# A change to a kernel

A Trainium2 kernel in raw Bass. Each change is traced through the code before it is run; then its result is given, and at the end why.

## The inputs

From the reference program:

~~~python
kernel_name = 'mk_conv_preact_d4_conv_nchw8_r4_adc212'
~~~

The reference program's inputs, by name, type and shape:

~~~text
x: float32 [2, 8, 256, 256]
L0_conv_w1: float32 [8, 256, 1024]
L0_conv_b1: float32 [8, 1024]
L0_conv_w2: float32 [8, 1024, 256]
L0_conv_b2: float32 [8, 256]
L1_conv_weight: float32 [8, 8, 3, 3]
L1_conv_bias: float32 [8]
L2_conv_w1: float32 [8, 256, 1024]
L2_conv_b1: float32 [8, 1024]
L2_conv_w2: float32 [8, 1024, 256]
L2_conv_b2: float32 [8, 256]
L3_conv_w1: float32 [8, 256, 1024]
L3_conv_b1: float32 [8, 1024]
L3_conv_w2: float32 [8, 1024, 256]
L3_conv_b2: float32 [8, 256]
~~~

## The kernel

This version passes the check below. Parts that the changes do not touch are left out, as marked.

~~~python
from contextlib import ExitStack
import concourse.bass as bass
import concourse.mybir as mybir
F32 = mybir.dt.float32
F32R = mybir.dt.float32r
ALU = mybir.AluOpType
ACT = mybir.ActivationFunctionType
AX = mybir.AxisListType
B, C, N, D, H = 2, 8, 256, 256, 1024
PART = 128
DC = D // PART
NC = N // PART
TOK = B * N
HT = H // PART
NPAIR = C // 2
LAYERS = 3
BCOLS = C * HT + C * DC
GN_EPS = 1e-5
RING = 4
KS = 3
ROWS = PART // C
OUTR = ROWS - (KS - 1)
NBLK = -(-D // OUTR)
LASTROW = D + 2 - ROWS
NP = N + 2
DP = D + 2
TILES = -(-NBLK // 2)
CRING = 3
GROUPS = [(-(-PART // OUTR), 6), (16, 8), (NBLK - 1, TILES - 1), (NBLK, TILES - 1)]
STORED = [end for end, tile in GROUPS]
def pieces_back():
    pieces = []
    for k in range(NBLK):
        d, end = OUTR * k, min(OUTR * (k + 1), D)
        j = d - LASTROW + 1 if k == NBLK - 1 else 1
        while d < end:
            c = d // PART
            n = min(end, (c + 1) * PART) - d
            if k not in STORED and pieces and n == OUTR and pieces[-1][3] == OUTR and pieces[-1][4] == c:
                k0, blocks, j0, nj, c, p0 = pieces.pop()
                pieces.append((k0, blocks + 1, j0, nj, c, p0))
            else:
                pieces.append((k, 1, j, n, c, d % PART))
            d, j = d + n, j + n
    return pieces
HALVED = (C - 1, C)
def units(E):
    return 2 * HT if isinstance(E, int) and E in HALVED else HT
def slots(E, layer=None):
    return HT * (E + sum(E > h for h in HALVED)) if isinstance(E, int) else HT * E + (2 * HT if layer else 0)
def evicts(E, layer=None):
    return DC * (E + sum(E > h for h in HALVED)) if isinstance(E, int) else DC * E + (2 * DC if layer else 0)
ONE_BATCH = {7: 0, 8: 1, 9: 0, 10: 1}
def batches(J):
    return (ONE_BATCH[J],) if isinstance(J, int) and J in ONE_BATCH else tuple(range(B))
def jobs_weighed(J, late):
    return B * J - sum(J > j for j in ONE_BATCH) if isinstance(J, int) else B * J - (len(ONE_BATCH) if late else 0)
USUAL = dict(sums=0, aggregate=1, mean=3, deviate=3, variance=5, eps=6, scale=7)
def jobs_of(P, ee, f):
    if not isinstance(P, int):
        if f == 0:
            return [(2 * P + ee, USUAL, 2 * P - 2 if ee else 2 * P + 2, P - 1 if ee else NPAIR)]
        return [] if ee else [(P + 7, USUAL, 2 * (P - NPAIR * f) + 2, NPAIR)]
    E = 2 * P + ee
    if E == 0:
        return [(1, dict(sums=4, aggregate=5, mean=6, deviate=6, variance=7), 2, NPAIR)]
    if E == 1:
        return [(1, dict(eps=0, scale=1), 2, NPAIR)]
    if E == 7:
        return [(6, USUAL, 4, 2),
                (7, dict(sums=10, aggregate=11, mean=12, deviate=12, variance=13, eps=13, scale=14), 6, 3)]
    if E == 8:
        return [(10, dict(sums=4, aggregate=4, mean=6, deviate=6, variance=7, eps=7, scale=7), 0, NPAIR),
                (11, dict(sums=9, aggregate=10, mean=12, deviate=12, variance=14, eps=14, scale=15), 2, NPAIR)]
    if P >= 5 and ee == 0 and P + 1 < LAYERS * NPAIR:
        return [(P + 7, USUAL, (2 * P + 2) % C, NPAIR)]
    return []
# ... lines 78 to 81 left out
def known(value):
    return value if isinstance(value, int) else -1
def norms_of(P, ee, f):
    E = 2 * P + ee
    if isinstance(P, int) and E in HALVED:
        return {} if E == C - 1 else {7: (E, 1, 10), 10: (E + 1, 0, 9), 12: (E + 1, 1, 10)}
    if isinstance(P, int) and E == LAYERS * C - 1:
        return {}
    if ee and f == 0 and not isinstance(P, int):
        J = 2 * P
    else:
        J = job_for(P + 1 if ee else P, f)
    return {2: (E + 1, 0, J), 4: (E + 1, 1, J)}
def split_at(P, ee, t):
    E = 2 * P + ee
    if isinstance(P, int):
        if E == LAYERS * C - 1:
            return None
        if E == C:
            return t - 6 if 6 <= t < 14 else None
    return t if t < HT else None
def build(nc, x, w1, b1, w2, b2, cw, cb, out):
    x1_dram = nc.dram_tensor("x1_scratch", (C, DP, TOK), F32, kind="Internal").ap()
    x2_dram = nc.dram_tensor("x2_scratch", (B, NBLK, ROWS, C, N), F32, kind="Internal").ap()
    with ExitStack() as ctx:
        def sb(name, shape, dt=F32, where=ctx):
            return where.enter_context(nc.sbuf_tensor(name, shape, dt))
        def bank(name):
            return ctx.enter_context(nc.psum_tensor(name, [PART, 512], F32))
        def sem(name):
            return ctx.enter_context(nc.semaphore(name))
        XT = sb("XT", [PART, DC, B, C, N])
        with ExitStack() as use:
            W1raw = sb("W1raw", [PART, DC, H], F32, use)
            W2raw = sb("W2raw", [PART, HT, D], F32, use)
        with ExitStack() as use:
            Ch = sb("Ch", [PART, CRING, 2, NP], F32R, use)
            Cl = sb("Cl", [PART, CRING, 2, NP], F32R, use)
        sb("W_region", [PART, DC * H + HT * D])
# ... lines 121 to 124 left out
        XN = sb("XN", [PART, B, DC, N])
# ... lines 126 to 132 left out
        BT = sb("BT", [PART, LAYERS * BCOLS])
        BN = sb("BN", [PART, B, 2, 6])
        MV = sb("MV", [PART, B, 2])
        MEAN = sb("MEAN", [PART, B])
        DM = sb("DM", [PART, B])
        Q = sb("Q", [PART, B])
        VE = sb("VE", [PART, B])
        RS = sb("RS", [PART, B])
        ST = sb("ST", [PART, NPAIR + 1, 2 * B])
        CST = sb("CST", [PART, 2 * B])
# ... lines 143 to 154 left out
        BAND = sb("BAND", [PART, KS, C, ROWS], F32R)
        CN = sb("CN", [PART, 2, 2, NP])
        with ExitStack() as use:
            NAT = sb("NAT", [PART, NPAIR, B, 2, NC, D], F32, use)
        with ExitStack() as use:
            XFIN = sb("XFIN", [PART, 2, DC, B, N], F32, use)
            OUTT = sb("OUTT", [PART, B, NC, D], F32, use)
        XC = sb("XC", [PART, B, NBLK, NP])
        HR = sb("HR", [PART, 2, TOK])
        Hh = sb("Hh", [PART, RING, TOK], F32R)
        Hl = sb("Hl", [PART, RING, TOK], F32R)
        G1 = [bank(f"G1_{i}") for i in range(2)]
        ACC = [[bank(f"ACC_{i}_{m}") for m in range(DC)] for i in range(2)]
        STAT = bank("STAT")
        TR = bank("TR")
        ROT = [ACC[1][0], ACC[1][1], ACC[0][0], ACC[0][1]]
# ... lines 171 to 176 left out
        q_done, var_mm, ve_done, rs_done, st_done = (sem("q_done"), sem("var_mm"), sem("ve_done"), sem("rs_done"),
                                                     sem("st_done"))
        whi, wlo = sem("whi"), sem("wlo")
        xn_done, xhi, xlo = sem("xn_done"), sem("xhi"), sem("xlo")
        g1_done, gelu_done, hhi, hlo, g2_done = (sem("g1_done"), sem("gelu_done"), sem("hhi"), sem("hlo"),
                                                 sem("g2_done"))
        evicted = sem("evicted")
# ... lines 184 to 191 left out
        x2_in = [sem(f"x2_in{b}") for b in range(B)]
# ... lines 193 to 195 left out
        def wait(eng, s, value):
            if not isinstance(value, int) or value > 0:
                eng.wait_ge(s, value)
        def acc(E, ee, b):
            return ACC[(ee + b) % 2]
        def batch_of(E, t):
            return t // HT if units(E) > HT else None
        def width(b):
            return TOK if b is None else N
        def evacuated(i):
            return (in_evac_dve, i // 2 - 2) if i % 2 == 0 else (in_evac_act, i // 2 + 3)
        @block.sync
        def _(sp):
# ... lines 209 to 212 left out
            def load_w1(f, e, E):
                wait(sp, wlo, 8 * E - 4)
                sp.dma_start(W1raw[:], w1[f][e].rearrange("(c p) h -> p c h", p=PART)).then_inc(w1_in, 16)
            def load_w2(f, e, E):
                wait(sp, wlo, 8 * E)
                sp.dma_start(W2raw[:], w2[f][e].rearrange("(t p) d -> p t d", p=PART)).then_inc(w2_in, 16)
# ... lines 219 to 276 left out
            def read_x2(b, n):
                sp.wait_ge(x2_out[b][n], 16 * (STORED[n] - (STORED[n - 1] if n else 0)))
                for k, blocks, j, nj, c, p0 in pieces_back():
                    if k < STORED[n] and (n == 0 or k >= STORED[n - 1]):
                        sp.dma_start(XT[p0:p0 + blocks * nj, c, b],
                                     x2_dram[b, k:k + blocks, j:j + nj].rearrange("k j o n -> k j (o n)")
                                     ).then_inc(x2_in[b], 16)
# ... lines 284 to 293 left out
            load_w1(1, 1, C + 1)
            load_w2(1, 1, C + 1)
# ... lines 296 to 353 left out
        def _(act):
            def x_evac(i):
                e, b = divmod(i, B)
                act.wait_ge(in_tr, i + 1)
                if i < 4:
                    act.wait_ge(bn_done, i + 1)
                src = ROT[i] if i < 4 else TR
                nc.scalar.activation(XT[:, :, b, e], src[:].rearrange("p (c n) -> p c n", c=DC), ACT.Copy
                                     ).then_inc(in_evac_act, 1)
            def w_hi(E, par, k, layer):
                if k < 4:
                    wait(act, w1_in, 16 * (E + 1))
                    wait(act, g1_done, slots(E - 1, layer))
                    c, hh = divmod(k, 2)
                    at = slice(hh * 512, hh * 512 + 512)
                    dst, src = W1h[:, par, c, at], W1raw[:, c, at]
                else:
                    wait(act, w2_in, 16 * (E + 1))
                    wait(act, g2_done, slots(E - 1, layer))
                    at = slice(2 * (k - 4), 2 * (k - 4) + 2)
                    dst, src = W2h[:, par, at], W2raw[:, at]
                nc.scalar.activation(dst, src, ACT.Copy).then_inc(whi, 1)
            def norm(E, par, e, b, J, layer):
                wait(act, st_done, J + 1)
                wait(act, xlo, 2 * E + b - 1)
                at = XT[:, :, b, e] if isinstance(e, int) else XT[:, :, b, bass.ds(e, 1)]
                nc.scalar.activation(XN[:, b], at, ACT.Identity, bias=ST[:, NPAIR, B + b:B + b + 1],
                                     scale=ST[:, NPAIR, b:b + 1]).then_inc(xn_done, 1)
                wait(act, xn_done, 2 * E + b + 1)
                wait(act, g1_done, slots(E - 1, layer))
                nc.scalar.activation(Xh[:, par, :, b], XN[:, b], ACT.Copy).then_inc(xhi, 1)
            def gelu(E, t, func, col, layer):
                s, n = slots(E, layer) + t, width(batch_of(E, t))
                wait(act, g1_done, s + 1)
                wait(act, hlo, s - 1)
                nc.scalar.activation(HR[:, t % 2, 0:n], G1[t % 2][:, 0:n], func, bias=BT[:, bass.ds(col, 1)]
                                     ).then_inc(gelu_done, 1)
                wait(act, gelu_done, s + 1)
                wait(act, g2_done, s - RING + 1)
                nc.scalar.activation(Hh[:, t % RING, 0:n], HR[:, t % 2, 0:n], ACT.Copy).then_inc(hhi, 1)
            def out_evac_step(E, b):
                n = E - 2 * C
                wait(act, out_tr, 2 * n + b + 1)
                wait(act, out_st[b], 16 * n)
                nc.scalar.activation(OUTT[:, b].rearrange("p c d -> p (c d)"), TR[:], ACT.Copy
                                     ).then_inc(out_evac, 1)
            def pair(P, f, func):
                for ee in range(2):
                    E, e = 2 * P + ee, 2 * (P - NPAIR * f) + ee
                    norms = norms_of(P, ee, f)
                    for t in range(units(E)):
                        gelu(E, t, func, BCOLS * f + HT * e + t % HT, f)
                        k = split_at(P, ee, t)
                        if k is not None:
                            w_hi(E + 1, 1 - ee, k, f)
                        if t in norms:
                            En, b, J = norms[t]
                            en = En % C if isinstance(En, int) else e + 1
                            norm(En, En % 2 if isinstance(En, int) else 1 - ee, en, b, J, f)
                        if known(E) == 0 and t in (0, 2):
                            x_evac(4 + t)
                        if known(E) == 1 and t % 2 == 0:
                            x_evac(8 + t)
                        if f == 2 and t in (5, 7):
                            if not isinstance(P, int) or E > 2 * C:
                                out_evac_step(E - 1, (t - 5) // 2)
            act.wait_ge(consts, 2)
            nc.scalar.activation(gelu_table[:], half[:], ACT.Gelu_apprx_tanh)
            for i in range(4):
# ... lines 423 to 433 left out
            pair(3, 0, ACT.Gelu_apprx_tanh)
            act.wait_ge(prep, 4 + KS)
            act.wait_ge(wlo, 8 * (C + 1))
            for q in range(B * TILES + 2):
                if q < B * TILES:
                    w = 1 if q % TILES == TILES - 1 else 2
                    wait(act, cn_done, q + 1)
                    wait(act, conv_mm, q - CRING + 1)
                    nc.scalar.activation(Ch[:, q % CRING, 0:w], CN[:, q % 2, 0:w], ACT.Copy).then_inc(chi, 1)
                if q >= 2:
# ... lines 444 to 446 left out
                    nc.scalar.activation(bank_q, bank_q, ACT.Identity, bias=conv_bias[:, 0:1],
                                         scale=conv_mean[:, 0:1]).then_inc(cscaled, 1)
                if q == 20:
                    norm(C, 0, 0, 0, 9, 1)
            pair(4, 1, ACT.Gelu_apprx_tanh)
            with act.Fori(5, 7) as P:
                pair(P, 1, ACT.Gelu_apprx_tanh)
            pair(7, 1, ACT.Gelu_apprx_tanh)
# ... lines 455 to 461 left out
        def _(dve):
            def x_evac(i):
                e, b = divmod(i, B)
                dve.wait_ge(in_tr, i + 1)
                nc.vector.tensor_copy(XT[:, :, b, e], TR[:].rearrange("p (c n) -> p c n", c=DC)
                                      ).then_inc(in_evac_dve, 1)
            def sums(J, e):
                for b in batches(J):
                    for i in range(2):
                        at = XT[:, :, b, e + i] if isinstance(e, int) else XT[:, :, b, bass.ds(e + i, 1)]
                        nc.vector.bn_stats(BN[:, b, i], at).then_inc(bn_done, 1)
            def sums_done(J, late=False):
                wait(dve, bn_done, 2 * (jobs_weighed(J, late) + len(batches(J))))
            def aggregate(J):
                for b in batches(J):
                    nc.vector.bn_aggr(MV[:, b], BN[:, b].rearrange("p i s -> p (i s)")).then_inc(mv_done, 1)
            def deviate(J):
                bs = batches(J)
                own = slice(bs[0], bs[-1] + 1)
                wait(dve, mean_mm, J + 1)
                nc.vector.tensor_copy(MEAN[:, own], STAT[:, own])
                nc.vector.tensor_tensor(DM[:, own], MV[:, own, 0], STAT[:, own], ALU.subtract).then_inc(dm_done, 1)
                wait(dve, dm_done, J + 1)
                for b in bs:
                    nc.vector.scalar_tensor_tensor(Q[:, b:b + 1], DM[:, b:b + 1], DM[:, b:b + 1], MV[:, b, 1:2],
                                                   ALU.mult, ALU.add).then_inc(q_done, 1)
            def add_eps(J):
                bs = batches(J)
                wait(dve, var_mm, J + 1)
                nc.vector.tensor_scalar(VE[:, bs[0]:bs[-1] + 1], STAT[:, B + bs[0]:B + bs[-1] + 1], GN_EPS, None,
                                        ALU.add).then_inc(ve_done, 1)
            def scale_shift(J, slot):
                bs = batches(J)
                own = slice(bs[0], bs[-1] + 1)
                wait(dve, rs_done, J + 1)
                at = slice(slot, slot + 1) if isinstance(slot, int) else bass.ds(slot, 1)
                nc.vector.tensor_copy(ST[:, at, own], RS[:, own].unsqueeze(1))
                nc.vector.scalar_tensor_tensor(ST[:, at, B + bs[0]:B + bs[-1] + 1], MEAN[:, own].unsqueeze(1), -1.0,
                                               RS[:, own].unsqueeze(1), ALU.mult, ALU.mult).then_inc(st_done, 1)
            def w_lo(E, par, k):
                wait(dve, whi, 8 * E + k + 1)
                if k < 4:
                    c, hh = divmod(k, 2)
                    at = slice(hh * 512, hh * 512 + 512)
                    dst, src, high = W1l[:, par, c, at], W1raw[:, c, at], W1h[:, par, c, at]
                else:
                    at = slice(2 * (k - 4), 2 * (k - 4) + 2)
                    dst, src, high = W2l[:, par, at], W2raw[:, at], W2h[:, par, at]
                nc.vector.tensor_tensor(dst, src, high.bitcast(F32), ALU.subtract).then_inc(wlo, 1)
            def x_lo(E, par, b):
                wait(dve, xhi, 2 * E + b + 1)
                nc.vector.tensor_tensor(Xl[:, par, :, b], XN[:, b], Xh[:, par, :, b].bitcast(F32), ALU.subtract
                                        ).then_inc(xlo, 1)
            def h_lo(E, t, layer):
                n = width(batch_of(E, t))
                wait(dve, hhi, slots(E, layer) + t + 1)
                nc.vector.tensor_tensor(Hl[:, t % RING, 0:n], HR[:, t % 2, 0:n],
                                        Hh[:, t % RING, 0:n].bitcast(F32), ALU.subtract).then_inc(hlo, 1)
            def evict(E, par, e, f, b=None):
                wait(dve, g2_done, slots(E, f) + (HT if b is None else (b + 1) * HT))
                if f == 2:
                    wait(dve, out_tr, 2 * (E - 2 * C) - 2)
                n = width(b)
                for m in range(DC):
                    bs = slice(0, B) if b is None else slice(b, b + 1)
                    at = XT[:, m, bs, e] if isinstance(e, int) else XT[:, m, bs, bass.ds(e, 1)]
                    dst = XFIN[:, par, m] if f == 2 else at
                    nc.vector.scalar_tensor_tensor(
                        dst, acc(E, par, b or 0)[m][:, 0:n].rearrange("p (b n) -> p b n", n=N),
                        BT[:, bass.ds(BCOLS * f + C * HT + DC * e + m, 1)],
                        at, ALU.add, ALU.add).then_inc(evicted, 1)
            def to_partitions(g, b):
                own = slice(g * PART // NPAIR, (g + 1) * PART // NPAIR)
                cols = slice(0, 2 * B) if b is None else slice(b, 2 * B, B)
                nc.vector.tensor_copy(CST[own, cols], ST[own, g, cols]).then_inc(cst_done, 1)
            def double_edges(b):
                dve.wait_ge(xc_in, 16 * 8 * (C - 1))
                dve.wait_ge(xc_last[b], 16 * 4)
                nc.vector.tensor_copy(XC[:, b, :, 0:1], XC[:, b, :, 1:2]).then_inc(pads, 1)
                nc.vector.tensor_copy(XC[:, b, :, NP - 1:NP], XC[:, b, :, N:N + 1]).then_inc(pads, 1)
            def pair(P, f):
                for ee in range(2):
                    E, e = 2 * P + ee, 2 * (P - NPAIR * f) + ee
                    jobs, norms = jobs_of(P, ee, f), norms_of(P, ee, f)
                    for t in range(units(E)):
                        for J, steps, src, slot in jobs:
                            if steps.get("aggregate") == t and steps["sums"] != t:
                                sums_done(J, f > 0)
                        if t == 2 and not (known(E) in (0, C)):
                            if known(E) == 2 * C:
                                evict(E - 1, 1 - ee, C - 1, 1)
                            elif known(E) == C + 1:
                                evict(C, 0, 0, 1, 1)
                            else:
                                evict(E - 1, 1 - ee, e - 1, f)
                        if t == HT + 2:
                            evict(E, ee, e, f, 0)
                        h_lo(E, t, f)
                        k = split_at(P, ee, t)
                        if k is not None:
                            w_lo(E + 1, 1 - ee, k)
                        for J, steps, src, slot in jobs:
                            if steps.get("sums") == t:
                                if known(E) == 0:
                                    for i in (7, 8):
                                        dve.wait_ge(*evacuated(i))
                                if known(E) == C:
                                    dve.wait_ge(x2_in[1], 16 * len(pieces_back()))
                                if known(J) == 7:
                                    dve.wait_ge(evicted, evicts(C) - DC)
                                elif f == 0 and ee:
                                    wait(dve, evicted, evicts(2 * P, 0))
                                elif known(P) == 7 or f == 2:
                                    wait(dve, evicted, evicts(2 * P - 4, 1))
                                sums(J, src)
                            if steps.get("aggregate") == t:
                                if steps["sums"] == t:
                                    sums_done(J, f > 0)
                                aggregate(J)
                            if steps.get("deviate") == t:
                                deviate(J)
                            if steps.get("eps") == t:
                                add_eps(J)
                            if steps.get("scale") == t:
                                if not (f == 0 and ee and known(E) != 1) and known(J) != 10:
                                    wait(dve, xn_done, 2 * (2 * P + 1) + 2)
                                scale_shift(J, slot)
                        if t in norms:
                            En, b, J = norms[t]
                            x_lo(En, En % 2 if isinstance(En, int) else 1 - ee, b)
                        if known(E) == 0 and t in (1, 3):
                            x_evac(4 + t)
                        if known(E) == 1 and t % 2 == 1:
                            x_evac(8 + t)
                        if known(E) == C - 1 and t == HT:
                            dve.wait_ge(st_done, 7)
                            for g in range(NPAIR - 1):
                                to_partitions(g, None)
                        if known(E) == C - 1 and t == 14:
                            dve.wait_ge(st_done, 8)
                            to_partitions(NPAIR - 1, 0)
# ... lines 603 to 701 left out
            pair(4, 1)
            with dve.Fori(5, 7) as P:
                pair(P, 1)
            pair(7, 1)
# ... lines 706 to 711 left out
        def _(pe):
            def x_transpose(i):
                e, b = divmod(i, B)
                if i % (2 * B) == 0:
                    pe.wait_ge(x_in[e // 2], 32)
                if i == 4:
                    pe.wait_ge(bias_t, 1)
                if i > 4:
                    pe.wait_ge(*evacuated(i))
                dst = ROT[i] if i < 4 else TR
                for c in range(DC):
                    for r in range(NC):
                        at = c * N + r * PART
                        ins = nc.tensor.transpose(dst[:, at:at + PART],
                                                  NAT[:, e // 2, b, e % 2, r, c * PART:(c + 1) * PART], ident[:])
                ins.then_inc(in_tr, 1)
            def mean_over_partitions(J, late=False):
                bs = batches(J)
                wait(pe, mv_done, jobs_weighed(J, late) + len(bs))
                wait(pe, ve_done, J)
                nc.tensor.matmul(STAT[:, bs[0]:bs[-1] + 1], ones_mean[:], MV[:, bs[0]:bs[-1] + 1, 0], start=True,
                                 stop=True).then_inc(mean_mm, 1)
            def variance_over_partitions(J, late=False):
                bs = batches(J)
                wait(pe, q_done, jobs_weighed(J, late) + len(bs))
                nc.tensor.matmul(STAT[:, B + bs[0]:B + bs[-1] + 1], ones_mean[:], Q[:, bs[0]:bs[-1] + 1], start=True,
                                 stop=True).then_inc(var_mm, 1)
            def g1(E, ee, t, layer):
                b = batch_of(E, t)
                wait(pe, gelu_done, slots(E, layer) + t - 1)
                if t % HT == 0:
                    wait(pe, xlo, 2 * E + (2 if b is None else b + 1))
                    wait(pe, wlo, 8 * E + 4)
                t8 = t % HT
                col = slice(t8 * PART, (t8 + 1) * PART)
                parts = [(w, xx, c) for c in range(DC) for w, xx in ((W1l, Xh), (W1h, Xl), (W1h, Xh))]
                for n, (w, xx, c) in enumerate(parts):
                    rhs = xx[:, ee, c].rearrange("p b n -> p (b n)") if b is None else xx[:, ee, c, b]
                    ins = nc.tensor.matmul(G1[t % 2][:, 0:width(b)], w[:, ee, c, col], rhs,
                                           start=n == 0, stop=n == len(parts) - 1)
                ins.then_inc(g1_done, 1)
            def g2(E, ee, t, layer):
                b = batch_of(E, t)
                n, s, t8 = width(b), slots(E, layer) + t, t % HT
                banks = acc(E, ee, b or 0)
                wait(pe, hhi, s + 1)
                if t8 == 0:
                    wait(pe, wlo, 8 * E + 8)
                    last = known(E) == C + 1 or (known(E) == C - 1 and b == 1)
                    wait(pe, evicted, evicts(E, layer) if last else evicts(E - 1, layer))
                for m in range(DC):
                    col = slice(m * PART, (m + 1) * PART)
                    high = Hh[:, t % RING, 0:n]
                    nc.tensor.matmul(banks[m][:, 0:n], W2l[:, ee, t8, col], high, start=t8 == 0, stop=False)
                    nc.tensor.matmul(banks[m][:, 0:n], W2h[:, ee, t8, col], high, start=False, stop=False)
                wait(pe, hlo, s + 1)
                for m in range(DC):
                    col = slice(m * PART, (m + 1) * PART)
                    ins = nc.tensor.matmul(banks[m][:, 0:n], W2h[:, ee, t8, col], Hl[:, t % RING, 0:n],
                                           start=False, stop=t8 == HT - 1)
                ins.then_inc(g2_done, 1)
            def out_transpose(E, par, b):
                n = E - 2 * C
                wait(pe, evicted, evicts(E + 1, 2))
                wait(pe, out_evac, 2 * n + b)
                for r in range(NC):
                    for c in range(DC):
                        at = r * D + c * PART
                        ins = nc.tensor.transpose(TR[:, at:at + PART], XFIN[:, par, c, b, r * PART:(r + 1) * PART],
                                                  ident[:])
                ins.then_inc(out_tr, 1)
            def pair(P, f):
                for ee in range(2):
                    E = 2 * P + ee
                    jobs = jobs_of(P, ee, f)
                    for t in range(units(E)):
                        g1(E, ee, t, f)
                        if t >= 2:
                            g2(E, ee, t - 2, f)
                        elif not (known(E) in (0, C)):
                            g2(E - 1, 1 - ee, t + units(E - 1) - 2, f)
                        for J, steps, src, slot in jobs:
                            if steps.get("mean") == t:
                                mean_over_partitions(J, f > 0)
                            if steps.get("variance") == t:
                                variance_over_partitions(J, f > 0)
                        if known(E) == 0 and t < 4:
                            x_transpose(4 + t)
                        if known(E) == 1:
                            x_transpose(8 + t)
                        if f == 2 and t in (4, 6) and (not isinstance(P, int) or E > 2 * C):
                            out_transpose(E - 1, 1 - ee, t // 2 - 2)
            def drain(E, f):
                for t in (units(E) - 2, units(E) - 1):
                    g2(E, 1, t, f)
            pe.wait_ge(consts, 3)
            for i in range(4):
                x_transpose(i)
# ... lines 810 to 842 left out
            with pe.Fori(5, 8) as P:
# ... lines 844 to 851 left out
_INS = {"x": (B, C, N, D)}
# ... lines 853 to 856 left out
def kernel(**inputs):
# ... lines 858 to 862 left out
    for name, shape in _INS.items():
        arrays[f"in_{name}"] = np.ascontiguousarray(inputs[name])
        t[name] = nc.dram_tensor(f"in_{name}", shape, F32, kind="ExternalInput").ap()
    out = nc.dram_tensor("out_x", (B, C, N, D), F32, kind="ExternalOutput").ap()
# ... lines 867 to 872 left out
~~~

## The check

Each version is built for the chip and then run in the instruction-level simulator with its race detector on. The run must end, and the outputs must be finite and agree with the reference within bounds. A version can fail by a data race, a semaphore race, a deadlock, NaN or inf, wrong values, a read of memory that it has not written, or a refusal by the build. The simulator fills memory that was never written with NaN and refuses most reads of bytes that still belong to an earlier tile.

## Change 1, to the kernel above

~~~diff
--- before.py
+++ after.py
@@ -43,13 +43,34 @@
                 pieces.append((k, 1, j, n, c, d % PART))
             d, j = d + n, j + n
     return pieces
-HALVED = (C - 1, C)
+HALVED = (C - 1, C, C + 1)
+CROSSED = (C, C + 1)
 def units(E):
     return 2 * HT if isinstance(E, int) and E in HALVED else HT
+def order(P):
+    if isinstance(P, int) and 2 * P in CROSSED:
+        return [(ee, b * HT + t) for b in range(B) for ee in range(2) for t in range(HT)]
+    return [(ee, t) for ee in range(2) for t in range(units(2 * P + ee if isinstance(P, int) else None))]
 def slots(E, layer=None):
-    return HT * (E + sum(E > h for h in HALVED)) if isinstance(E, int) else HT * E + (2 * HT if layer else 0)
+    return HT * (E + sum(E > h for h in HALVED)) if isinstance(E, int) else (
+        HT * E + (len(HALVED) * HT if layer else 0))
+def slot_of(E, t, layer=None):
+    if isinstance(E, int) and E in CROSSED:
+        return slots(C) + (t // HT * 2 + E - C) * HT + t % HT
+    return slots(E, layer) + t
+def norm_of(E, b):
+    return 2 * C + 2 * b + E - C if isinstance(E, int) and E in CROSSED else 2 * E + b
 def evicts(E, layer=None):
-    return DC * (E + sum(E > h for h in HALVED)) if isinstance(E, int) else DC * E + (2 * DC if layer else 0)
+    return DC * (E + sum(E > h for h in HALVED)) if isinstance(E, int) else (
+        DC * E + (len(HALVED) * DC if layer else 0))
+def evicts_for(E, b, layer):
+    if not isinstance(E, int):
+        return evicts(E - 1, layer)
+    if E == C - 1:
+        return evicts(E) if b else evicts(E - 1)
+    if E in CROSSED:
+        return evicts(C) + (2 * b + E - C - 1) * DC if b or E > C else evicts(C)
+    return evicts(E) - DC if E == C + 2 else evicts(E - 1)
 ONE_BATCH = {7: 0, 8: 1, 9: 0, 10: 1}
 def batches(J):
     return (ONE_BATCH[J],) if isinstance(J, int) and J in ONE_BATCH else tuple(range(B))
@@ -69,9 +90,11 @@
     if E == 7:
         return [(6, USUAL, 4, 2),
                 (7, dict(sums=10, aggregate=11, mean=12, deviate=12, variance=13, eps=13, scale=14), 6, 3)]
-    if E == 8:
-        return [(10, dict(sums=4, aggregate=4, mean=6, deviate=6, variance=7, eps=7, scale=7), 0, NPAIR),
-                (11, dict(sums=9, aggregate=10, mean=12, deviate=12, variance=14, eps=14, scale=15), 2, NPAIR)]
+    if E == C:
+        return [(11, dict(mean=8, deviate=8, variance=10, eps=10, scale=12), 2, NPAIR)]
+    if E == C + 1:
+        return [(10, dict(sums=0, aggregate=0, mean=2, deviate=2, variance=3, eps=4, scale=4), 0, NPAIR),
+                (11, dict(sums=6, aggregate=7), 2, NPAIR)]
     if P >= 5 and ee == 0 and P + 1 < LAYERS * NPAIR:
         return [(P + 7, USUAL, (2 * P + 2) % C, NPAIR)]
     return []
@@ -84,7 +107,8 @@
 def norms_of(P, ee, f):
     E = 2 * P + ee
     if isinstance(P, int) and E in HALVED:
-        return {} if E == C - 1 else {7: (E, 1, 10), 10: (E + 1, 0, 9), 12: (E + 1, 1, 10)}
+        return {C - 1: {}, C: {4: (C + 1, 0, 9), 10: (C + 1, 1, 10), 13: (C + 2, 0, 11)},
+                C + 1: {5: (C, 1, 10), 9: (C + 2, 1, 11)}}[E]
     if isinstance(P, int) and E == LAYERS * C - 1:
         return {}
     if ee and f == 0 and not isinstance(P, int):
@@ -98,7 +122,9 @@
         if E == LAYERS * C - 1:
             return None
         if E == C:
-            return t - 6 if 6 <= t < 14 else None
+            return t + 4 if t < 4 else None
+        if E == C + 1:
+            return t - HT if t >= HT else None
     return t if t < HT else None
 def build(nc, x, w1, b1, w2, b2, cw, cb, out):
     x1_dram = nc.dram_tensor("x1_scratch", (C, DP, TOK), F32, kind="Internal").ap()
@@ -111,13 +137,8 @@
         def sem(name):
             return ctx.enter_context(nc.semaphore(name))
         XT = sb("XT", [PART, DC, B, C, N])
-        with ExitStack() as use:
-            W1raw = sb("W1raw", [PART, DC, H], F32, use)
-            W2raw = sb("W2raw", [PART, HT, D], F32, use)
-        with ExitStack() as use:
-            Ch = sb("Ch", [PART, CRING, 2, NP], F32R, use)
-            Cl = sb("Cl", [PART, CRING, 2, NP], F32R, use)
-        sb("W_region", [PART, DC * H + HT * D])
+        W1raw = sb("W1raw", [PART, DC, H])
+        W2raw = sb("W2raw", [PART, HT, D])
         W1h = sb("W1h", [PART, 2, DC, H], F32R)
         W1l = sb("W1l", [PART, 2, DC, H], F32R)
         W2h = sb("W2h", [PART, 2, HT, D], F32R)
@@ -161,6 +182,9 @@
             OUTT = sb("OUTT", [PART, B, NC, D], F32, use)
         XC = sb("XC", [PART, B, NBLK, NP])
         HR = sb("HR", [PART, 2, TOK])
+        with ExitStack() as use:
+            Ch = sb("Ch", [PART, CRING, 2, NP], F32R, use)
+            Cl = sb("Cl", [PART, CRING, 2, NP], F32R, use)
         Hh = sb("Hh", [PART, RING, TOK], F32R)
         Hl = sb("Hl", [PART, RING, TOK], F32R)
         G1 = [bank(f"G1_{i}") for i in range(2)]
@@ -197,7 +221,7 @@
             if not isinstance(value, int) or value > 0:
                 eng.wait_ge(s, value)
         def acc(E, ee, b):
-            return ACC[(ee + b) % 2]
+            return ACC[(ee + b) % 2 if known(E) == C - 1 else ee]
         def batch_of(E, t):
             return t // HT if units(E) > HT else None
         def width(b):
@@ -274,6 +298,9 @@
             for b in range(B):
                 store_x1(C - 1, (b,), x1_last[b])
                 load_xc(C - 1, (b,), x1_last[b], 48, xc_last[b])
+                if b == 0:
+                    load_w1(1, 1, C + 1)
+                    load_w2(1, 1, C + 1)
             def read_x2(b, n):
                 sp.wait_ge(x2_out[b][n], 16 * (STORED[n] - (STORED[n - 1] if n else 0)))
                 for k, blocks, j, nj, c, p0 in pieces_back():
@@ -291,8 +318,6 @@
                     for n, (end, tile) in enumerate(GROUPS):
                         if i == tile:
                             read_x2(b, n)
-            load_w1(1, 1, C + 1)
-            load_w2(1, 1, C + 1)
             with sp.Fori(2, C) as e:
                 load_w1(1, e, C + e)
                 load_w2(1, e, C + e)
@@ -363,27 +388,28 @@
             def w_hi(E, par, k, layer):
                 if k < 4:
                     wait(act, w1_in, 16 * (E + 1))
-                    wait(act, g1_done, slots(E - 1, layer))
+                    wait(act, g1_done, slots(E - 1, layer) if known(E) != C + 2 else slots(E) - HT)
                     c, hh = divmod(k, 2)
                     at = slice(hh * 512, hh * 512 + 512)
                     dst, src = W1h[:, par, c, at], W1raw[:, c, at]
                 else:
                     wait(act, w2_in, 16 * (E + 1))
-                    wait(act, g2_done, slots(E - 1, layer))
+                    wait(act, g2_done, slots(E - 1, layer) if known(E) != C + 2 else slots(E) - HT)
                     at = slice(2 * (k - 4), 2 * (k - 4) + 2)
                     dst, src = W2h[:, par, at], W2raw[:, at]
                 nc.scalar.activation(dst, src, ACT.Copy).then_inc(whi, 1)
             def norm(E, par, e, b, J, layer):
                 wait(act, st_done, J + 1)
-                wait(act, xlo, 2 * E + b - 1)
+                m = norm_of(E, b)
+                wait(act, xlo, m if known(E) == C + 1 else m - 1)
                 at = XT[:, :, b, e] if isinstance(e, int) else XT[:, :, b, bass.ds(e, 1)]
                 nc.scalar.activation(XN[:, b], at, ACT.Identity, bias=ST[:, NPAIR, B + b:B + b + 1],
                                      scale=ST[:, NPAIR, b:b + 1]).then_inc(xn_done, 1)
-                wait(act, xn_done, 2 * E + b + 1)
-                wait(act, g1_done, slots(E - 1, layer))
+                wait(act, xn_done, m + 1)
+                wait(act, g1_done, slots(E - 1, layer) if known(E) != C + 2 else slot_of(C, (b + 1) * HT))
                 nc.scalar.activation(Xh[:, par, :, b], XN[:, b], ACT.Copy).then_inc(xhi, 1)
             def gelu(E, t, func, col, layer):
-                s, n = slots(E, layer) + t, width(batch_of(E, t))
+                s, n = slot_of(E, t, layer), width(batch_of(E, t))
                 wait(act, g1_done, s + 1)
                 wait(act, hlo, s - 1)
                 nc.scalar.activation(HR[:, t % 2, 0:n], G1[t % 2][:, 0:n], func, bias=BT[:, bass.ds(col, 1)]
@@ -398,25 +424,24 @@
                 nc.scalar.activation(OUTT[:, b].rearrange("p c d -> p (c d)"), TR[:], ACT.Copy
                                      ).then_inc(out_evac, 1)
             def pair(P, f, func):
-                for ee in range(2):
+                for ee, t in order(P):
                     E, e = 2 * P + ee, 2 * (P - NPAIR * f) + ee
                     norms = norms_of(P, ee, f)
-                    for t in range(units(E)):
-                        gelu(E, t, func, BCOLS * f + HT * e + t % HT, f)
-                        k = split_at(P, ee, t)
-                        if k is not None:
-                            w_hi(E + 1, 1 - ee, k, f)
-                        if t in norms:
-                            En, b, J = norms[t]
-                            en = En % C if isinstance(En, int) else e + 1
-                            norm(En, En % 2 if isinstance(En, int) else 1 - ee, en, b, J, f)
-                        if known(E) == 0 and t in (0, 2):
-                            x_evac(4 + t)
-                        if known(E) == 1 and t % 2 == 0:
-                            x_evac(8 + t)
-                        if f == 2 and t in (5, 7):
-                            if not isinstance(P, int) or E > 2 * C:
-                                out_evac_step(E - 1, (t - 5) // 2)
+                    gelu(E, t, func, BCOLS * f + HT * e + t % HT, f)
+                    k = split_at(P, ee, t)
+                    if k is not None:
+                        w_hi(E + 1, 1 - ee, k, f)
+                    if t in norms:
+                        En, b, J = norms[t]
+                        en = En % C if isinstance(En, int) else e + 1
+                        norm(En, En % 2 if isinstance(En, int) else 1 - ee, en, b, J, f)
+                    if known(E) == 0 and t in (0, 2):
+                        x_evac(4 + t)
+                    if known(E) == 1 and t % 2 == 0:
+                        x_evac(8 + t)
+                    if f == 2 and t in (5, 7):
+                        if not isinstance(P, int) or E > 2 * C:
+                            out_evac_step(E - 1, (t - 5) // 2)
             act.wait_ge(consts, 2)
             nc.scalar.activation(gelu_table[:], half[:], ACT.Gelu_apprx_tanh)
             for i in range(4):
@@ -433,7 +458,7 @@
                 pair(P, 0, ACT.Gelu_apprx_tanh)
             pair(3, 0, ACT.Gelu_apprx_tanh)
             act.wait_ge(prep, 4 + KS)
-            act.wait_ge(wlo, 8 * (C + 1))
+            act.wait_ge(g2_done, slots(C))
             for q in range(B * TILES + 2):
                 if q < B * TILES:
                     w = 1 if q % TILES == TILES - 1 else 2
@@ -448,6 +473,8 @@
                                          scale=conv_mean[:, 0:1]).then_inc(cscaled, 1)
                 if q == 20:
                     norm(C, 0, 0, 0, 9, 1)
+            for k in range(4):
+                w_hi(C + 1, 1, k, 1)
             pair(4, 1, ACT.Gelu_apprx_tanh)
             with act.Fori(5, 7) as P:
                 pair(P, 1, ACT.Gelu_apprx_tanh)
@@ -509,16 +536,16 @@
                     dst, src, high = W2l[:, par, at], W2raw[:, at], W2h[:, par, at]
                 nc.vector.tensor_tensor(dst, src, high.bitcast(F32), ALU.subtract).then_inc(wlo, 1)
             def x_lo(E, par, b):
-                wait(dve, xhi, 2 * E + b + 1)
+                wait(dve, xhi, norm_of(E, b) + 1)
                 nc.vector.tensor_tensor(Xl[:, par, :, b], XN[:, b], Xh[:, par, :, b].bitcast(F32), ALU.subtract
                                         ).then_inc(xlo, 1)
             def h_lo(E, t, layer):
                 n = width(batch_of(E, t))
-                wait(dve, hhi, slots(E, layer) + t + 1)
+                wait(dve, hhi, slot_of(E, t, layer) + 1)
                 nc.vector.tensor_tensor(Hl[:, t % RING, 0:n], HR[:, t % 2, 0:n],
                                         Hh[:, t % RING, 0:n].bitcast(F32), ALU.subtract).then_inc(hlo, 1)
             def evict(E, par, e, f, b=None):
-                wait(dve, g2_done, slots(E, f) + (HT if b is None else (b + 1) * HT))
+                wait(dve, g2_done, slot_of(E, HT - 1 if b is None else (b + 1) * HT - 1, f) + 1)
                 if f == 2:
                     wait(dve, out_tr, 2 * (E - 2 * C) - 2)
                 n = width(b)
@@ -540,66 +567,68 @@
                 nc.vector.tensor_copy(XC[:, b, :, 0:1], XC[:, b, :, 1:2]).then_inc(pads, 1)
                 nc.vector.tensor_copy(XC[:, b, :, NP - 1:NP], XC[:, b, :, N:N + 1]).then_inc(pads, 1)
             def pair(P, f):
-                for ee in range(2):
+                for ee, t in order(P):
                     E, e = 2 * P + ee, 2 * (P - NPAIR * f) + ee
                     jobs, norms = jobs_of(P, ee, f), norms_of(P, ee, f)
-                    for t in range(units(E)):
-                        for J, steps, src, slot in jobs:
-                            if steps.get("aggregate") == t and steps["sums"] != t:
+                    for J, steps, src, slot in jobs:
+                        if steps.get("aggregate") == t and steps["sums"] != t:
+                            sums_done(J, f > 0)
+                    if known(E) in CROSSED and t % HT == 2:
+                        if (ee, t) != (0, 2):
+                            evict(E - 1 if ee else E + 1, 1 - ee, 1 - ee, f, t // HT if ee else 0)
+                    elif known(E) == C + 2 and t == 2:
+                        evict(E - 1, 1, e - 1, f, 1)
+                    elif t == 2 and known(E) != 0:
+                        if known(E) == 2 * C:
+                            evict(E - 1, 1 - ee, C - 1, 1)
+                        else:
+                            evict(E - 1, 1 - ee, e - 1, f)
+                    elif t == HT + 2:
+                        evict(E, ee, e, f, 0)
+                    h_lo(E, t, f)
+                    k = split_at(P, ee, t)
+                    if k is not None:
+                        w_lo(E + 1, 1 - ee, k)
+                    for J, steps, src, slot in jobs:
+                        if steps.get("sums") == t:
+                            if known(E) == 0:
+                                for i in (7, 8):
+                                    dve.wait_ge(*evacuated(i))
+                            if known(J) == 10:
+                                dve.wait_ge(x2_in[1], 16 * len(pieces_back()))
+                            if known(J) == 7:
+                                dve.wait_ge(evicted, evicts(C) - DC)
+                            elif f == 0 and ee:
+                                wait(dve, evicted, evicts(2 * P, 0))
+                            elif known(P) == 7 or f == 2:
+                                wait(dve, evicted, evicts(2 * P - 4, 1))
+                            sums(J, src)
+                        if steps.get("aggregate") == t:
+                            if steps["sums"] == t:
                                 sums_done(J, f > 0)
-                        if t == 2 and not (known(E) in (0, C)):
-                            if known(E) == 2 * C:
-                                evict(E - 1, 1 - ee, C - 1, 1)
-                            elif known(E) == C + 1:
-                                evict(C, 0, 0, 1, 1)
-                            else:
-                                evict(E - 1, 1 - ee, e - 1, f)
-                        if t == HT + 2:
-                            evict(E, ee, e, f, 0)
-                        h_lo(E, t, f)
-                        k = split_at(P, ee, t)
-                        if k is not None:
-                            w_lo(E + 1, 1 - ee, k)
-                        for J, steps, src, slot in jobs:
-                            if steps.get("sums") == t:
-                                if known(E) == 0:
-                                    for i in (7, 8):
-                                        dve.wait_ge(*evacuated(i))
-                                if known(E) == C:
-                                    dve.wait_ge(x2_in[1], 16 * len(pieces_back()))
-                                if known(J) == 7:
-                                    dve.wait_ge(evicted, evicts(C) - DC)
-                                elif f == 0 and ee:
-                                    wait(dve, evicted, evicts(2 * P, 0))
-                                elif known(P) == 7 or f == 2:
-                                    wait(dve, evicted, evicts(2 * P - 4, 1))
-                                sums(J, src)
-                            if steps.get("aggregate") == t:
-                                if steps["sums"] == t:
-                                    sums_done(J, f > 0)
-                                aggregate(J)
-                            if steps.get("deviate") == t:
-                                deviate(J)
-                            if steps.get("eps") == t:
-                                add_eps(J)
-                            if steps.get("scale") == t:
-                                if not (f == 0 and ee and known(E) != 1) and known(J) != 10:
-                                    wait(dve, xn_done, 2 * (2 * P + 1) + 2)
-                                scale_shift(J, slot)
-                        if t in norms:
-                            En, b, J = norms[t]
-                            x_lo(En, En % 2 if isinstance(En, int) else 1 - ee, b)
-                        if known(E) == 0 and t in (1, 3):
-                            x_evac(4 + t)
-                        if known(E) == 1 and t % 2 == 1:
-                            x_evac(8 + t)
-                        if known(E) == C - 1 and t == HT:
-                            dve.wait_ge(st_done, 7)
-                            for g in range(NPAIR - 1):
-                                to_partitions(g, None)
-                        if known(E) == C - 1 and t == 14:
-                            dve.wait_ge(st_done, 8)
-                            to_partitions(NPAIR - 1, 0)
+                            aggregate(J)
+                        if steps.get("deviate") == t:
+                            deviate(J)
+                        if steps.get("eps") == t:
+                            add_eps(J)
+                        if steps.get("scale") == t:
+                            if not (f == 0 and ee and known(E) != 1) and known(J) != 10:
+                                wait(dve, xn_done, 2 * (2 * P + 1) + 2)
+                            scale_shift(J, slot)
+                    if t in norms:
+                        En, b, J = norms[t]
+                        x_lo(En, En % 2 if isinstance(En, int) else 1 - ee, b)
+                    if known(E) == 0 and t in (1, 3):
+                        x_evac(4 + t)
+                    if known(E) == 1 and t % 2 == 1:
+                        x_evac(8 + t)
+                    if known(E) == C - 1 and t == HT:
+                        dve.wait_ge(st_done, 7)
+                        for g in range(NPAIR - 1):
+                            to_partitions(g, None)
+                    if known(E) == C - 1 and t == 14:
+                        dve.wait_ge(st_done, 8)
+                        to_partitions(NPAIR - 1, 0)
             for i in range(4):
                 e, b = divmod(i, B)
                 dve.wait_ge(in_tr, i + 1)
@@ -699,6 +728,8 @@
                     scale_shift(9, NPAIR)
                 if q == 21:
                     x_lo(C, 0, 0)
+            for k in range(4):
+                w_lo(C + 1, 1, k)
             pair(4, 1)
             with dve.Fori(5, 7) as P:
                 pair(P, 1)
@@ -738,9 +769,9 @@
                                  stop=True).then_inc(var_mm, 1)
             def g1(E, ee, t, layer):
                 b = batch_of(E, t)
-                wait(pe, gelu_done, slots(E, layer) + t - 1)
+                wait(pe, gelu_done, slot_of(E, t, layer) - 1)
                 if t % HT == 0:
-                    wait(pe, xlo, 2 * E + (2 if b is None else b + 1))
+                    wait(pe, xlo, norm_of(E, B - 1 if b is None else b) + 1)
                     wait(pe, wlo, 8 * E + 4)
                 t8 = t % HT
                 col = slice(t8 * PART, (t8 + 1) * PART)
@@ -752,13 +783,12 @@
                 ins.then_inc(g1_done, 1)
             def g2(E, ee, t, layer):
                 b = batch_of(E, t)
-                n, s, t8 = width(b), slots(E, layer) + t, t % HT
+                n, s, t8 = width(b), slot_of(E, t, layer), t % HT
                 banks = acc(E, ee, b or 0)
                 wait(pe, hhi, s + 1)
                 if t8 == 0:
                     wait(pe, wlo, 8 * E + 8)
-                    last = known(E) == C + 1 or (known(E) == C - 1 and b == 1)
-                    wait(pe, evicted, evicts(E, layer) if last else evicts(E - 1, layer))
+                    wait(pe, evicted, evicts_for(E, b, layer))
                 for m in range(DC):
                     col = slice(m * PART, (m + 1) * PART)
                     high = Hh[:, t % RING, 0:n]
@@ -781,26 +811,26 @@
                                                   ident[:])
                 ins.then_inc(out_tr, 1)
             def pair(P, f):
-                for ee in range(2):
+                steps_of_pair = order(P)
+                for u, (ee, t) in enumerate(steps_of_pair):
                     E = 2 * P + ee
-                    jobs = jobs_of(P, ee, f)
-                    for t in range(units(E)):
-                        g1(E, ee, t, f)
-                        if t >= 2:
-                            g2(E, ee, t - 2, f)
-                        elif not (known(E) in (0, C)):
-                            g2(E - 1, 1 - ee, t + units(E - 1) - 2, f)
-                        for J, steps, src, slot in jobs:
-                            if steps.get("mean") == t:
-                                mean_over_partitions(J, f > 0)
-                            if steps.get("variance") == t:
-                                variance_over_partitions(J, f > 0)
-                        if known(E) == 0 and t < 4:
-                            x_transpose(4 + t)
-                        if known(E) == 1:
-                            x_transpose(8 + t)
-                        if f == 2 and t in (4, 6) and (not isinstance(P, int) or E > 2 * C):
-                            out_transpose(E - 1, 1 - ee, t // 2 - 2)
+                    g1(E, ee, t, f)
+                    if u >= 2:
+                        ee2, t2 = steps_of_pair[u - 2]
+                        g2(2 * P + ee2, ee2, t2, f)
+                    elif not (known(E) in (0, C)):
+                        g2(E - 1, 1, t + units(E - 1) - 2, f)
+                    for J, steps, src, slot in jobs_of(P, ee, f):
+                        if steps.get("mean") == t:
+                            mean_over_partitions(J, f > 0)
+                        if steps.get("variance") == t:
+                            variance_over_partitions(J, f > 0)
+                    if known(E) == 0 and t < 4:
+                        x_transpose(4 + t)
+                    if known(E) == 1:
+                        x_transpose(8 + t)
+                    if f == 2 and t in (4, 6) and (not isinstance(P, int) or E > 2 * C):
+                        out_transpose(E - 1, 1 - ee, t // 2 - 2)
             def drain(E, f):
                 for t in (units(E) - 2, units(E) - 1):
                     g2(E, 1, t, f)
~~~

### Trace

**Step 1. The hunks in order.**
- `HALVED` gains C+1, `CROSSED`, `order`, `slot_of`, `norm_of` and `evicts_for` are new; they alter the wait values on g1_done, gelu_done, hhi, hlo, g2_done, xhi, xlo, xn_done and evicted.
- `jobs_of`: jobs 10 and 11 are spread over E=9 and E=8 (BN, MV, STAT, ST).
- `norms_of`: norms of E=8 b1, E=9 and E=10 are placed inside the crossed pair (XN, Xh, Xl).
- `split_at`: E=8 splits k=4..7 of layer 9, E=9 splits layer 10 at t=8..15 (W1h/W2h, whi/wlo).
- `build`: W1raw and W2raw stand alone; Ch and Cl now share bytes with Hh and Hl.
- `acc`: ACC bank by `ee`, except at E=7.
- sync: `load_w1(1, 1, C + 1)` and `load_w2` move earlier.
- ACT: `w_hi`, `norm`, `gelu`, the `pair` loop, the wait before the conv, and an added `w_hi` loop.
- DVE: `x_lo`, `h_lo`, `evict`, `pair`, and an added `w_lo` loop.
- PE: `g1`, `g2` and `pair`.

**Step 2. Slot numbers.** With HALVED=(7,8,9), slots(7)=56, slots(8)=8*(8+1)=72 and slots(10)=8*13=104. `order(4)` runs (8, t 0..7), (9, t 0..7), (8, t 8..15), (9, t 8..15). `slot_of(8,0)`=72, `slot_of(9,0)`=80, `slot_of(8,8)`=72+16=88, `slot_of(9,8)`=72+24=96, `slot_of(9,15)`=103. The slots are consecutive, and the symbolic form for E=10 gives 80+24=104. The numbering is consistent.

**Step 3. Memory layout.** Do Ch and Cl fit over Hh and Hl? Each of Ch, Cl takes 3*2*258*4 = 6192 bytes, 12384 together; Hh and Hl take 16384, so nothing grows. W_region was 16384 bytes, as are W1raw plus W2raw. Does the conv overwrite a live Hh? `act.wait_ge(g2_done, slots(C))` waits for 72, so every layer-0 g2 has finished reading. On the way back, gelu(8,0) waits for g1_done 73, whose matmul follows the conv matmuls on PE, and the Trainium skill's TensorE page states that MATMULs complete in program order. That closes it.

**Step 4. Weights of layer 9 and 10.** The load waits are wlo ≥ 8*9-4 = 68 and 72, both met by the layer-8 splits inside E=7. The added `w_hi(C + 1, 1, k, 1)` waits for w1_in 160 and g1_done 72, met before the pair. Layer 10's W1raw load waits wlo 76, reached by the added `w_lo` loop, and its W2raw load waits 80, reached at E=8 t=3. At E=9 t=8, `w_hi(10,0,0)` waits for g1_done ≥ 104-8 = 96; the gelu just before waited for 97. These pass.

**Step 5. Jobs 10 and 11.** Job 10 runs at E=9 t=0..4, after `dve.wait_ge(x2_in[1], ...)`. Job 11 sums at E=9 t=6, aggregates at t=7, and continues at E=8 t=8..12. Does the ST write of job 11 overtake norm(9,1), which uses job 10's values? `wait(dve, xn_done, 2 * (2 * P + 1) + 2)` is 20, and norm_of(9,1)=19 raises xn_done to 20 at E=8 t=10, before the scale at t=12. It is ordered.

**Step 6. Evictions inside the pair.** evicts(8)=18. `evicts_for` gives 18, 18, 20, 22 for (8,b0), (9,b0), (8,b1), (9,b1). DVE evicts (8,b0) at (9,2), (9,b0) at (8,10), (8,b1) at (9,10), making 20, 22, 24. Each bank's reuse waits for its own eviction: (8,b1) needs 20, (9,b1) needs 22. Sound.

**Step 7. Norms and their waits.** In issue order:
- norm(9,0) at E=8 t=4: m=17, xlo ≥ 17, met by x_lo(8,0).
- norm(8,1) at E=9 t=5: m=18, xlo ≥ 17.
- norm(9,1) at E=8 t=10: m=19, xlo ≥ 19, met by x_lo(8,1).
- norm(10,0) at E=8 t=13: m=20, xlo ≥ 19. Its Xh copy waits `slot_of(C, (b + 1) * HT)` = slot_of(8,8) = 88. ACT has just done gelu at slot 93, which waited for g1_done 94, so this is met.
- norm(10,1) at E=9 t=9: m=21, xlo ≥ 20, reachable. Its copy waits slot_of(8,16).

Is slot_of(8,16) the end of E=8's second batch? That end is 96. The code computes `slots(C) + (t // HT * 2 + E - C) * HT + t % HT` = 72 + (2*2+0)*8 + 0 = 104. So ACT waits for g1_done ≥ 104, which means every g1 of E=9 too.

**Step 8. Can g1_done reach 104 while ACT waits there?** The call stands in ACT's `pair` after `gelu(9, 9)`, slot 97. After its increment gelu_done is 98. ACT's queue is in order, so gelu(9,10), slot 98, comes after the norm and cannot issue.

PE's line is `wait(pe, gelu_done, slot_of(E, t, layer) - 1)`. Slot 99 (t=11) needs 98 and may run, bringing g1_done to 100. Slot 100 (t=12) needs gelu_done ≥ 99, which only gelu at slot 98 gives. PE may also stop earlier in a g2 that needs hhi, but never later. Thus g1_done stays at or below 100 and ACT waits for 104.

Could another engine raise either semaphore? In the printed code g1_done is incremented only by `g1` and gelu_done only by `gelu`. Does `known(E) != C + 2` skip the branch? The call comes from `pair(4, 1, ...)`, where P is an int; norms_of gives `9: (C + 2, 1, 11)`, so E=10 and b=1, and the branch is taken. DVE then stops at x_lo(10,1), waiting for xhi 22. The cycle ACT → PE → ACT is closed on every schedule.

**Step 9. What follows the pair.** P=5 is met only inside `Fori(5, 7)`, on PE inside `Fori(5, 8)`, so `known(E)` is -1 and the branch `known(E) == C + 2 and t == 2` in DVE is never taken. There `evict(E - 1, 1 - ee, e - 1, f)` would evict both batches at width 512, while E=9's batch 0 has already been evicted and the bank's first 256 columns hold batch 1. If PE's left-out loop body calls `pair(P, 1)`, its g2 for E=9's last two tiles would likewise be 512 wide. That would spoil values, but it lies after the blocked point.

**Step 10. Weighing.** The stop in step 8 is certain and comes first: ACT waits for g1_done 104 at E=9 t=9 while PE can reach at most 100. The wrong eviction of step 9 would come later. No earlier race or refusal showed in the traced places. The forecast is a deadlock in the crossed pair.

Verdict before the run: it deadlocks (chance of passing: 3 in 100).

### Result

The version deadlocked.

~~~text
DeadlockException: Deadlock detected!
simulate(): machine quiescent with 54 timeline(s) still parked — deadlock:
  core 0 I-1568: parked on SemWait { wait: SyncWait { sync_type: semaphore, id: 129, ant_name: Some("g1_done"), wait_mode: sem_ge_imm, wait_value: Some(104), wait_reg: None }, receive_overhead_ns: 8 }
  core 0 I-3817: parked on SemWait { wait: SyncWait { sync_type: semaphore, id: 127, ant_name: Some("xhi"), wait_mode: sem_ge_imm, wait_value: Some(22), wait_reg: None }, receive_overhead_ns: 7 }
  core 0 I-495: parked on SemWait { wait: SyncWait { sync_type: semaphore, id: 121, ant_name: Some("ve_done"), wait_mode: sem_ge_reg, wait_value: None, wait_reg: Some("Pool_tmp_492") }, receive_overhead_ns: 35 }
[cut]
~~~

## Trying a fix

Steps 7 and 8 found it: I-1568 wants g1_done 104 because slot_of(8, 16) skips E=9's second batch, and xhi 22 hangs behind it. The last g1 reader of E=8's batch b is what counts: 80, then 96. Step 9's symbolic P=5 needs mending too, on three engines.

~~~diff
--- before.py
+++ after.py
@@ -407,5 +407,5 @@
                                      scale=ST[:, NPAIR, b:b + 1]).then_inc(xn_done, 1)
                 wait(act, xn_done, m + 1)
-                wait(act, g1_done, slots(E - 1, layer) if known(E) != C + 2 else slot_of(C, (b + 1) * HT))
+                wait(act, g1_done, slots(E - 1, layer) if known(E) != C + 2 else slot_of(C, (b + 1) * HT - 1) + 1)
                 nc.scalar.activation(Xh[:, par, :, b], XN[:, b], ACT.Copy).then_inc(xhi, 1)
             def gelu(E, t, func, col, layer):
@@ -477,6 +477,6 @@
                 w_hi(C + 1, 1, k, 1)
             pair(4, 1, ACT.Gelu_apprx_tanh)
-            with act.Fori(5, 7) as P:
-                pair(P, 1, ACT.Gelu_apprx_tanh)
+            pair(5, 1, ACT.Gelu_apprx_tanh)
+            pair(6, 1, ACT.Gelu_apprx_tanh)
             pair(7, 1, ACT.Gelu_apprx_tanh)
             pair(8, 2, ACT.Gelu)
@@ -732,6 +732,6 @@
                 w_lo(C + 1, 1, k)
             pair(4, 1)
-            with dve.Fori(5, 7) as P:
-                pair(P, 1)
+            pair(5, 1)
+            pair(6, 1)
             pair(7, 1)
             pair(8, 2)
@@ -871,5 +871,6 @@
                 ins.then_inc(conv_mm, 1)
             pair(4, 1)
-            with pe.Fori(5, 8) as P:
+            pair(5, 1)
+            with pe.Fori(6, 8) as P:
                 pair(P, 1)
             pair(8, 2)
~~~

ACT's gelu at slot 97 already needs g1_done 98, so 96 cannot block. With P=5 an int, PE finishes E=9 at width 256 and DVE evicts only batch 1; the counts stay 104 and 26, equal to the symbolic forms. The risk is in left-out lines: the PE loop body is likely only pair(P, 1), job_for must give 11 and 12, and a wait elsewhere may still use old counts. A pass is more likely than not. Chance of passing: 74 in 100.

The patched version passed the check.

The run confirms that the corrected wait, with its values 80 and 96, and the peeled P=5 work together; nothing ran on a chip. The patch cures the deadlock and keeps the crossed order. It gives up the rolled loop for P=5 and P=6 on ACT and DVE, and its first trip on PE. The text before the run says that P=5 needs mending on three engines. By the printed code only DVE and PE need it: on ACT the printed tests on P and E choose the same work at P=5 either way, leaving aside `job_for`, which is left out. P=6 needed no peeling on either engine. The values of `job_for` rest on left-out lines, as the forecast said; the PE loop body is shown by the patch's hunk, and it is `pair(P, 1)` alone. The peeling was not run apart from the wait.

## Why change 1 failed

A wait for the end of a batch needs the slot of its last tile plus one. The rule comes from `slot_of`, in which the index after a batch jumps over the other layer's eight slots. Before the change a layer's slots were consecutive, so the next index was also the end.

The peeling rests on a second rule: a test of `known(E)` for a particular layer is never met while P is symbolic, so a trip that must be treated apart needs an int P. A chip would likely hang at the old wait too (not run).

The trace in hindsight. The forecast of a deadlock was right. Step 8 decided it, with the 104 found at the end of step 7, and both hold.

Step 9's second fault was never run by itself: the failing version stopped earlier, and the patched version mends both at once. By the printed code the DVE part is real: with a symbolic P, the eviction of E=9 covers both batches at 512 columns, although batch 0 was evicted before and batch 1 holds the first 256. The part about PE's last two g2 tiles, which step 9 leaves open, is real too: the patch's hunk shows that the loop body is `pair(P, 1)`, and with a symbolic P the call `g2(E - 1, 1, t + units(E - 1) - 2, f)` gets no batch and so runs 512 wide.

To carry over. When a change interleaves two layers' slots, recompute each "end of batch" wait as the last slot plus one, since the slot function at the next index jumps over the other layer's slots. Check also that code in a symbolic loop after the interleaved part still recognises its first trip.
